# A change to a kernel

A Trainium2 kernel in raw Bass. Each change is traced through the code before it is run; then its result is given, and at the end why.

## The inputs

From the reference program:

~~~python
kernel_name = 'mk_flamingo_gated_d4_seqx_r4_c07a69'
~~~

The reference program's inputs, by name, type and shape:

~~~text
x: float32 [32, 112, 256]
ctx_1024: float32 [32, 375, 256]
mask_BxS2_bk0: bool [32, 375]
mask_BxSxS2_fk0: float32 [32, 112, 375]
mask_BxS2_bf1: bool [32, 375]
mask_BxSxS2_ik1: int32 [32, 112, 375]
g_xattn: float32 [4]
g_ffn: float32 [4]
L0_xattn_Wq: float32 [256, 256]
L0_xattn_bq: float32 [256]
L0_xattn_Wk: float32 [256, 256]
L0_xattn_bk: float32 [256]
L0_xattn_Wo: float32 [256, 256]
L0_xattn_bo: float32 [256]
L0_ffn_Wr: float32 [256, 8]
L0_ffn_norm_w: float32 [8, 256]
L0_ffn_Wg: float32 [8, 256, 512]
L0_ffn_Wu: float32 [8, 256, 512]
L0_ffn_Wd: float32 [8, 512, 256]
L0_ffn_f_norm: float32 [256]
L0_ffn_fWg: float32 [256, 128]
L0_ffn_fWu: float32 [256, 128]
L0_ffn_fWd: float32 [128, 256]
L1_ffn_ew: float32 [6, 3]
L1_ffn_act_w: float32 [6]
L1_ffn_We: float32 [20, 256, 256]
L1_ffn_be: float32 [20, 256]
L1_ffn_Wq: float32 [6, 256, 256]
L1_ffn_Wk: float32 [6, 256, 256]
L1_ffn_Wv: float32 [6, 256, 256]
L1_ffn_Wo: float32 [6, 256, 256]
L1_ffn_ln_g: float32 [256]
L1_ffn_ln_b: float32 [256]
L2_xattn_Wq: float32 [256, 256]
L2_xattn_bq: float32 [256]
L2_xattn_Wk: float32 [256, 256]
L2_xattn_bk: float32 [256]
L2_xattn_Wv: float32 [256, 256]
L2_xattn_bv: float32 [256]
L2_xattn_Wo: float32 [256, 256]
L2_xattn_bo: float32 [256]
L2_ffn_ternary_weight: int32 [256, 256]
L2_ffn_bias: float32 [256]
L2_ffn_act_scale: float32 []
L3_xattn_gamma: float32 [256]
L3_xattn_beta: float32 [256]
L3_ffn_router_w: float32 [8, 256]
L3_ffn_router_b: float32 [8]
L3_ffn_expert_weights: float32 [8, 256, 256]
~~~

## The kernel

This version passes the check below. Parts that the changes do not touch are left out, as marked.

~~~python
import concourse.bass as bass
from concourse import mybir
from itertools import count as counter
F32 = mybir.dt.float32
U32 = mybir.dt.uint32
I32 = mybir.dt.int32
U8 = mybir.dt.uint8
ALU = mybir.AluOpType
ACT = mybir.ActivationFunctionType
AX = mybir.AxisListType
B, S, D, L = 32, 112, 256, 375
P = 128
DC = D // P
KC = 3
KR = L // KC
# ... lines 16 to 151 left out
        mm = pe.matmul(k.ps[0:S, o.BIAS, D:2 * D], o.bk[:, c:c + 1].broadcast_to([P, S]), o.wq[:, c, :], start=c == 0, stop=c == DC - 1)
    mm.then_inc(o.s["columns_ready"], 1)
def first_attention(k, m, t):
    nc = k.nc
    CT, XR, AHEAD, LAG = 4, 4, 10, 3
    with nc.cleanup_on_exit():
# ... lines 158 to 164 left out
        w.ctx_t = sb(nc, "ctx_t", [P, CT, DC, L], F32)
# ... lines 166 to 171 left out
        xn = w.xn = sb(nc, "xn", [S, XR, D], F32)
        xn_t = sb(nc, "xn_t", [P, 2, DC, S], F32)
# ... lines 174 to 176 left out
        add = sb(nc, "add", [S, 2, L], F32)
# ... lines 178 to 183 left out
        XNT, Q, SCORE, PT, ATT, OUT = 0, 1, 2, 4, 5, 6
# ... lines 185 to 199 left out
        with nc.Block() as block:
# ... lines 201 to 289 left out
            def _(dve):
# ... lines 291 to 309 left out
                def mask_scores(j):
                    u, v = j % 2, j % LAG
                    dve.wait_ge(s["scores_done"], j + 1)
                    dve.wait_ge(s["masks_done"], j + 1)
                    if j >= LAG:
                        dve.wait_ge(s["probs_transposed"], j - LAG + 1)
                    dve.tensor_tensor_reduce(out=probs[:, v, :], in0=k.ps[0:S, SCORE + u, 0:L], in1=add[:, u, :], scale=1.0, scalar=BIG,
                                             op0=ALU.add, op1=ALU.min, accum_out=neg_top[:, v:v + 1]).then_inc(s["logits_done"], 1)
# ... lines 318 to 328 left out
                    dve.scalar_tensor_tensor(x, k.ps[0:S, OUT + j % 2, 0:D], gain[:, j:j + 1], x, ALU.mult, ALU.add).then_inc(s["residual_done"], 1)
# ... lines 330 to 384 left out
            def _(act):
# ... lines 386 to 430 left out
                for j in range(B + LAG):
# ... lines 432 to 449 left out
                    if j == 20:
                        act.wait_ge(m.s["shared_loaded"], 80)
                        for c in range(DC):
                            act.activation(m.fwu[:, c, :], m.fwu[:, c, :], ACT.Copy, scale=m.f_norm[:, c:c + 1]).then_inc(m.s["up_scaled"], 1)
                shared_scalars(k, t, q, act)
            @block.tensor
            def _(pe):
                def transpose_xn(j):
                    pe.wait_ge(s["normed"], j + 1)
                    if j:
                        pe.wait_ge(s["xn_t_copied"], j)
# ... lines 461 to 463 left out
                def project_q(j):
                    u = j % 2
                    pe.wait_ge(s["xn_t_copied"], j + 1)
# ... lines 467 to 484 left out
                def transpose_probs(j):
                    u = j % 2
                    pe.wait_ge(s["probs_done"], j + 1)
                    if j:
                        pe.wait_ge(s["probs_t_copied"], j)
                    for r in range(KC):
                        mm = pe.transpose(k.ps[0:KR, PT, r * S:(r + 1) * S], probs[:, j % LAG, r * KR:(r + 1) * KR], k.ident[0:S, 0:S])
                    mm.then_inc(s["probs_transposed"], 1)
                def transpose_token(b):
                    pe.wait_ge(t.s["normed"], b + 1)
                    pe.wait_ge(s["xn_t_copied"], min(b + TOKENS + 2, B))
# ... lines 496 to 512 left out
                def attend(j):
                    u = j % 2
                    if j < NB:
                        pe.wait_ge(k.ctx_first[j], 16)
                    else:
                        pe.wait_ge(ctx_loaded[j % NB], 16 * (j // NB))
                    pe.wait_ge(s["probs_t_copied"], j + 1)
                    if j:
                        pe.wait_ge(s["att_copied"], j)
                    for a in range(DC):
                        for r in range(KC):
                            mm = pe.matmul(k.ps[:, ATT, a * S:(a + 1) * S], k.ctx_sb[0:KR, j % NB, r, a * P:(a + 1) * P], probs_t[:, u, r, :],
                                           start=r == 0, stop=r == KC - 1)
                    mm.then_inc(s["att_done"], 1)
                def project_out(j):
# ... lines 528 to 531 left out
                    if j >= 2:
                        pe.wait_ge(s["residual_done"], j - 1)
# ... lines 534 to 591 left out
def first_routed_norm(k, r, act, j):
    act.wait_ge(r.shifts_done, 1)
    act.activation(r.xn[:, j, :], batch(k.x_sb, j), ACT.Identity, bias=r.shift[:, j:j + 1], scale=r.rstd[:, j:j + 1]).then_inc(r.normed, 1)
# ... lines 595 to 599 left out
        mm = pe.transpose(k.ps[:, R_XT + j % 2, a * S:(a + 1) * S], r.xn[:, j % NB, a * P:(a + 1) * P], k.ident[0:S, 0:S])
    mm.then_inc(r.transposed, 1)
def routed_copy(k, r, act, j):
    act.wait_ge(r.transposed, j + 1)
    act.activation(r.xn_t[:, :, j * S:(j + 1) * S], k.ps[:, R_XT + j % 2, 0:DC * S].rearrange("p (a t) -> p a t", a=DC), ACT.Copy).then_inc(r.xt_copied, 1)
# ... lines 605 to 609 left out
        mm = pe.matmul(k.ps[:, R_LOGITS, t * E3:(t + 1) * E3], r.xn_t[:, c, t * P:(t + 1) * P], r.rw_t[:, c, :], start=c == 0, stop=c == DC - 1)
# ... lines 611 to 638 left out
    r.xn = sb(nc, "xn", [S, NB, D], F32)
    r.xn_t = sb(nc, "xn_t", [P, DC, B * S], F32)
# ... lines 641 to 655 left out
def masked_storage(k, e):
    nc = k.nc
    e.mask_in = sb(nc, "mask_in", [S, MASKED_MR, 2, L], I32)
    e.ctx_t = sb(nc, "ctx_t", [P, MASKED_CT, DC, L], F32)
    e.gamma = sb(nc, "gamma", [S, D], F32)
    e.beta = sb(nc, "beta", [S, D], F32)
    e.ctx_t_loaded = [sem(nc, f"ctx_t{j}_loaded") for j in range(MASKED_CT)]
# ... lines 663 to 673 left out
def load_masked_ctx_t(k, e, sp, j):
    sp.dma_start(e.ctx_t[:, j % MASKED_CT, :, :], k.ctx_t_dram[j]).then_inc(e.ctx_t_loaded[j % MASKED_CT], 16)
# ... lines 676 to 685 left out
def masked_attention(k, r, e):
# ... lines 687 to 690 left out
    CT, MR, LAG, XR, AHEAD = MASKED_CT, MASKED_MR, 3, 4, 10
    with nc.cleanup_on_exit():
        xn = sb(nc, "xn", [S, XR, D], F32)
        xn_t = sb(nc, "xn_t", [P, 2, DC, S], F32)
        size = sb(nc, "size", [S, 2, L], F32)
        masked = sb(nc, "masked", [S, 1], F32)
        add = sb(nc, "add", [S, 2, L], F32)
# ... lines 698 to 703 left out
        mask_in, ctx_t, gamma, beta = e.mask_in, e.ctx_t, e.gamma, e.beta
# ... lines 705 to 708 left out
        XNT, SCORE, PT, OUT = 0, 2, 4, 6
# ... lines 710 to 715 left out
        with nc.Block() as block:
            @block.sync
            def _(sp):
# ... lines 719 to 724 left out
                sp.wait_ge(s["residual_done"], NB)
# ... lines 726 to 763 left out
            def _(dve):
                def norm(j):
# ... lines 766 to 769 left out
                    dve.tensor_scalar(xn[:, j % XR, :], batch(k.x_sb, j), e.mean_var[:, j, 0:1], e.rstd[:, j:j + 1], ALU.subtract, ALU.mult).then_inc(s["normed"], 1)
                def mask_scores(j):
                    u, v = j % 2, j % LAG
                    dve.wait_ge(s["scores_done"], j + 1)
                    dve.wait_ge(s["add_done"], j + 1)
                    if j >= 2:
                        dve.wait_ge(s["logits_done"], j - 1)
                    dve.scalar_tensor_tensor(kept[:, u, :], add[:, u, :], 0.0, k.ps[0:S, SCORE + u, 0:L], ALU.is_equal, ALU.mult).then_inc(s["kept_done"], 1)
                    dve.wait_ge(s["kept_done"], j + 1)
                    if j >= LAG:
                        dve.wait_ge(s["probs_transposed"], j - LAG + 1)
                    dve.tensor_tensor_reduce(out=probs[:, v, :], in0=kept[:, u, :], in1=add[:, u, :], scale=1.0, scalar=BIG,
                                             op0=ALU.add, op1=ALU.min, accum_out=neg_top[:, v:v + 1]).then_inc(s["logits_done"], 1)
# ... lines 783 to 793 left out
                def add_normed(j):
# ... lines 795 to 798 left out
                    dve.scalar_tensor_tensor(x, o_scaled[:, j % 2, :], gain[:, j:j + 1], x, ALU.mult, ALU.add).then_inc(s["residual_done"], 1)
# ... lines 800 to 809 left out
                for j in range(B + LAG + 1):
# ... lines 811 to 818 left out
                    if B - NB - 4 <= j < B - 4:
                        i = j - (B - NB - 4)
                        dve.wait_ge(s["residual_done"], i + 1)
# ... lines 822 to 827 left out
            def _(act):
# ... lines 829 to 836 left out
                def copy_xn(j):
# ... lines 838 to 841 left out
                    act.activation(xn_t[:, u, :, :], k.ps[:, XNT + u, 0:DC * S].rearrange("p (c q) -> p c q", c=DC), ACT.Copy,
                                   scale=-SCALE).then_inc(s["xn_t_copied"], 1)
# ... lines 844 to 848 left out
                def copy_probs_t(j):
# ... lines 850 to 853 left out
                    act.activation(probs_t[:, u, :, :], k.ps[0:KR, PT + u, 0:KC * S].rearrange("p (c q) -> p c q", c=KC), ACT.Copy).then_inc(s["probs_t_copied"], 1)
# ... lines 855 to 887 left out
            def _(pe):
                def transpose_xn(j):
                    u = j % 2
                    pe.wait_ge(s["normed"], j + 1)
                    if j >= 2:
                        pe.wait_ge(s["xn_t_copied"], j - 1)
# ... lines 894 to 896 left out
                def scores(j):
                    u = j % 2
                    pe.wait_ge(s["xn_t_copied"], j + 1)
# ... lines 900 to 905 left out
                def transpose_probs(j):
                    u = j % 2
                    pe.wait_ge(s["probs_done"], j + 1)
                    if j >= 2:
                        pe.wait_ge(s["probs_t_copied"], j - 1)
                    for r in range(KC):
                        mm = pe.transpose(k.ps[0:KR, PT + u, r * S:(r + 1) * S], probs[:, j % LAG, r * KR:(r + 1) * KR], k.ident[0:S, 0:S])
                    mm.then_inc(s["probs_transposed"], 1)
                def attend(j):
                    u = j % 2
                    if j >= NB:
                        pe.wait_ge(ctx_loaded[j % NB], 16 * (j // NB))
                    pe.wait_ge(s["probs_t_copied"], j + 1)
                    if j >= 2:
                        pe.wait_ge(s["o_centred"], j - 1)
                    for r in range(KC):
                        mm = pe.matmul(k.ps[0:S, OUT + u, 0:D], probs_t[:, u, r, :], k.ctx_sb[0:KR, j % NB, r, :], start=r == 0, stop=r == KC - 1)
                    mm.then_inc(s["att_done"], 1)
                transpose_xn(0)
                for j in range(B + LAG):
# ... lines 926 to 929 left out
                    if j == B + 1:
                        pe.wait_ge(s["xn_t_copied"], B)
# ... lines 932 to 1032 left out
def token_sizes(k, w, pool, g):
    cut = slice(g * G, (g + 1) * G)
    pool.wait_ge(w.s["vars_scaled"], GH * (g + 1))
    pool.tensor_tensor(w.r_inv[:, cut], w.var_eps[:, cut], k.half[0:S, 0:G], ALU.pow).then_inc(w.s["sizes_done"], 1)
# ... lines 1037 to 1139 left out
        mm = pe.matmul(at[:, (j + 1) * E:G * E].rearrange("p (g e) -> p g e", e=E), k.ones[0:S, 0:S],
                       t.routes[:, j, :].unsqueeze(1).broadcast_to([S, G - 1 - j, E]), start=False, stop=j == G - 2)
# ... lines 1142 to 1255 left out
def shared_scalars(k, t, q, act):
    s = q.s
    def copy(n):
        h, c = divmod(n, DC)
        act.wait_ge(s["last_transposed"], n + 1)
        act.activation(q.last_t[:, h, c, :], k.ps[:, q.XT + n % 2, 0:HS], ACT.Copy).then_inc(s["last_copied"], 1)
# ... lines 1262 to 1275 left out
def shared_products(k, w, t, q, pe, PLACES):
    s = q.s
    xr_t = t.xr_t + [q.last_t[:, h, :, :] for h in range(GH)]
    def transpose(n):
        h, c = divmod(n, DC)
        if n == 0:
            pe.wait_ge(q.free["xn_t_copied"], B)
            pe.wait_ge(t.s["xt_copied"], G * LAST)
        if n == 1:
            pe.wait_ge(q.free["q_copied"], B)
        if n >= 2:
            pe.wait_ge(s["last_copied"], n - 1)
        for i in range(HB):
            pe.wait_ge(t.s["normed"], G * LAST + h * HB + i + 1)
            mm = pe.transpose(k.ps[:, q.XT + n % 2, i * S:(i + 1) * S], t.xr[LAST][:, h * HB + i, c * P:(c + 1) * P], k.ident[0:S, 0:S])
        mm.then_inc(s["last_transposed"], 1)
# ... lines 1292 to 1307 left out
        for bank, weights, read, done in ((q.GATE, w.fwg, "gated_done", "gate_done"), (q.UP, w.fwu, "hidden_done", "up_done")):
# ... lines 1309 to 1313 left out
    def down(n):
        g, h = divmod(n, GH)
        pe.wait_ge(s["hidden_done"], n + 1)
        if n == 0:
            pe.wait_ge(q.free["residual_done"], B)
# ... lines 1319 to 1347 left out
def run_experts(k, w, net):
    nc = k.nc
    UNITS_E = CAPACITY // UR
    N = E * UNITS_E
    with nc.cleanup_on_exit():
# ... lines 1353 to 1357 left out
        rows_in = [sem(nc, f"rows{u}_in") for u in range(N)]
        rows_out = [sem(nc, f"rows{u}_out") for u in range(N)]
# ... lines 1360 to 1445 left out
                def transpose(u):
                    pe.wait_ge(rows_in[u], 16)
                    if u:
                        pe.wait_ge(s["rows_copied"], u)
                    for c in range(DC):
                        for t in range(TILES):
                            mm = pe.transpose(k.ps[:, RT + c, t * P:(t + 1) * P], rows[:, u % 2, t, c * P:(c + 1) * P], k.ident[:, :])
                    mm.then_inc(s["transposed"], 1)
# ... lines 1454 to 1486 left out
def gathered_attention(k, w, net):
# ... lines 1488 to 1490 left out
    CT, MR, LAG, XR, FR = 4, 3, 3, 4, 5
# ... lines 1492 to 1496 left out
    with nc.cleanup_on_exit():
        mask_in = sb(nc, "mask_in", [S, MR, 2, L], F32)
        ctx_t = sb(nc, "ctx_t", [P, CT, DC, L], F32)
# ... lines 1500 to 1506 left out
        xn = sb(nc, "xn", [S, XR, D], F32)
        xn_t = sb(nc, "xn_t", [P, 2, DC, S], F32)
        keep = sb(nc, "keep", [S, 2, L], F32)
        add = sb(nc, "add", [S, 2, L], F32)
# ... lines 1511 to 1517 left out
        XNT, SCORE, PT, OUT, PRODUCT, BIAS = 0, 1, 3, 4, 6, 7
# ... lines 1519 to 1528 left out
        ctx_t_loaded = [sem(nc, f"ctx_t{j}_loaded") for j in range(CT)]
        mask_loaded = [sem(nc, f"mask{j}_loaded") for j in range(MR)]
        with nc.Block() as block:
            @block.sync
            def _(sp):
# ... lines 1534 to 1537 left out
                def load_ctx_t(j):
                    if j >= CT:
                        sp.wait_ge(s["scores_done"], j - CT + 1)
                    sp.dma_start(ctx_t[:, j % CT, :, :], k.ctx_t_dram[j]).then_inc(ctx_t_loaded[j % CT], 16)
# ... lines 1542 to 1586 left out
            def _(dve):
# ... lines 1588 to 1599 left out
                def norm(j):
# ... lines 1601 to 1604 left out
                    dve.tensor_scalar(xn[:, j % XR, :], batch(k.x_sb, j), mean_var[:, j, 0:1], rstd[:, j:j + 1], ALU.subtract, ALU.mult).then_inc(s["normed"], 1)
                def mask_scores(j):
                    u, v = j % 2, j % LAG
                    dve.wait_ge(s["scores_done"], j + 1)
                    dve.wait_ge(s["keep_done"], j + 1)
                    if j >= 2:
                        dve.wait_ge(s["logits_done"], j - 1)
                    dve.scalar_tensor_tensor(kept[:, u, :], k.ps[0:S, SCORE + u, 0:L], -1.0, keep[:, u, :], ALU.add, ALU.mult).then_inc(s["kept_done"], 1)
                    dve.wait_ge(s["kept_done"], j + 1)
                    dve.wait_ge(s["add_done"], j + 1)
                    if j >= LAG:
                        dve.wait_ge(s["probs_transposed"], j - LAG + 1)
                    dve.tensor_tensor_reduce(out=probs[:, v, :], in0=kept[:, u, :], in1=add[:, u, :], scale=1.0, scalar=BIG,
                                             op0=ALU.add, op1=ALU.min, accum_out=neg_top[:, v:v + 1]).then_inc(s["logits_done"], 1)
# ... lines 1619 to 1624 left out
                def residual(j):
# ... lines 1626 to 1628 left out
                    dve.scalar_tensor_tensor(x, k.ps[0:S, OUT + j % 2, 0:D], gain[:, j:j + 1], x, ALU.mult, ALU.add).then_inc(s["residual_done"], 1)
                def next_statistics(j):
                    dve.wait_ge(s["residual_done"], j + 1)
# ... lines 1632 to 1671 left out
            def _(act):
# ... lines 1673 to 1684 left out
                def copy_xn(j):
# ... lines 1686 to 1689 left out
                    act.activation(xn_t[:, u, :, :], k.ps[:, XNT, 0:DC * S].rearrange("p (c q) -> p c q", c=DC), ACT.Copy,
                                   scale=-SCALE).then_inc(s["xn_t_copied"], 1)
# ... lines 1692 to 1696 left out
                def copy_probs_t(j):
# ... lines 1698 to 1701 left out
                    act.activation(probs_t[:, u, :, :], k.ps[0:KR, PT, 0:KC * S].rearrange("p (c q) -> p c q", c=KC), ACT.Copy,
                                   scale=k.tg[0:KR, 1:2]).then_inc(s["probs_t_copied"], 1)
# ... lines 1704 to 1728 left out
            def _(pe):
                def transpose_xn(j):
                    pe.wait_ge(s["normed"], j + 1)
                    if j >= 1:
                        pe.wait_ge(s["xn_t_copied"], j)
# ... lines 1734 to 1736 left out
                def scores(j):
                    u = j % 2
                    pe.wait_ge(s["xn_t_copied"], j + 1)
# ... lines 1740 to 1745 left out
                def transpose_probs(j):
                    pe.wait_ge(s["probs_done"], j + 1)
                    if j >= 1:
                        pe.wait_ge(s["probs_t_copied"], j)
                    for r in range(KC):
                        mm = pe.transpose(k.ps[0:KR, PT, r * S:(r + 1) * S], probs[:, j % LAG, r * KR:(r + 1) * KR], k.ident[0:S, 0:S])
                    mm.then_inc(s["probs_transposed"], 1)
                def attend(j):
                    u = j % 2
                    if j >= NB:
                        pe.wait_ge(ctx_loaded[j % NB], 16 * (j // NB))
                    pe.wait_ge(s["probs_t_copied"], j + 1)
                    if j == 0:
                        pe.wait_ge(s["products_copied"], FIRST)
                    if j >= 2:
                        pe.wait_ge(s["residual_done"], j - 1)
                    for r in range(KC):
                        mm = pe.matmul(k.ps[0:S, OUT + u, 0:D], probs_t[:, u, r, :], k.ctx_sb[0:KR, j % NB, r, :], start=r == 0, stop=r == KC - 1)
                    mm.then_inc(s["att_done"], 1)
# ... lines 1765 to 1815 left out
H2, HD2 = 16, D // 16
VW = 32
UNIT = 4
UNITS = H2 // UNIT
QSCALE = HD2 ** -0.5
PARITIES = 2
def many_headed_storage(k, m):
    nc = k.nc
    m.wq_t, m.wk_t, m.wv_t, m.wo_t = (k.ctx_sb[:, i, 0:DC, :] for i in range(4))
    m.ctx_t = [k.ctx_sb[:, i, :, :].rearrange("p r d -> p (r d)")[:, 0:DC * L].rearrange("p (c l) -> p c l", c=DC) for i in (4, 5)]
# ... lines 1826 to 1832 left out
    m.ctx_t_loaded = [sem(nc, f"ctx_t{j}_loaded") for j in range(2)]
def searched_network(k, w, m):
    nc = k.nc
    edges = searched_edges()
    with nc.cleanup_on_exit():
# ... lines 1838 to 1845 left out
        xn = sb(nc, "xn", [S, PAIR, D], F32)
# ... lines 1847 to 1858 left out
        EVEN, ODD, SCORE, PT = 0, 1, 2, 6
# ... lines 1860 to 1884 left out
        with nc.Block() as block:
            @block.sync
            def _(sp):
# ... lines 1888 to 1892 left out
                for j in range(2):
                    sp.dma_start(m.ctx_t[j], k.ctx_t_dram[j]).then_inc(m.ctx_t_loaded[j], 16)
            @block.gpsimd
            def _(pool):
                pool.memset(m.head_scale, -QSCALE).then_inc(m.s["filled"], 1)
                pool.wait_ge(m.s["filled"], 1)
                pool.affine_select(out=m.head_scale, in_=m.head_scale, compare_op=ALU.is_gt, fill=0.0,
                                   base=1, pattern=[[-HD2, P // HD2]], channel_multiplier=1).then_inc(m.s["narrowed"], 1)
                pool.wait_ge(m.s["narrowed"], 1)
                pool.affine_select(out=m.head_scale, in_=m.head_scale, compare_op=ALU.is_gt, fill=0.0,
                                   base=HD2, pattern=[[HD2, P // HD2]], channel_multiplier=-1).then_inc(m.s["narrowed"], 1)
# ... lines 1904 to 2034 left out
            def _(act):
                def copy_input(g):
                    bank = SCORE + g if g < STREAMS else EVEN
                    act.wait_ge(s["input_transposed"], g + 1)
                    act.activation(node_slot(0, g % STREAMS), k.ps[:, bank, 0:DC * PS].rearrange("p (a t) -> p a t", a=DC),
                                   ACT.Copy).then_inc(s["input_copied"], 1)
                def copy_final(g):
# ... lines 2042 to 2046 left out
                    act.activation(fin[:, g % 2, :, :], k.ps[0:S, EVEN, :].rearrange("p (b d) -> p b d", b=PAIR), ACT.Copy).then_inc(s["final_copied"], 1)
# ... lines 2048 to 2063 left out
                def copy_att(m):
# ... lines 2065 to 2067 left out
                    act.activation(att_t[:, :, :], k.ps[:, EVEN, 0:DC * PS].rearrange("p (a t) -> p a t", a=DC),
                                   ACT.Copy).then_inc(s["att_copied"], 1)
                def copy_probs_t(m, b):
# ... lines 2071 to 2073 left out
                    act.activation(probs_t[:, b, :, :].rearrange("p (o i) t -> p o (i t)", o=2),
                                   k.ps[0:S, PT:PT + 2, 0:HEADS // 2 * S], ACT.Copy).then_inc(s["probs_t_copied"], 1)
# ... lines 2076 to 2097 left out
            def _(pe):
# ... lines 2099 to 2145 left out
                def transpose_probs(m, b):
                    pe.wait_ge(s["probs_normed"], m + 1)
                    if m or b:
                        pe.wait_ge(s["probs_t_copied"], PAIR * m + b)
                    for h in range(HEADS):
                        mm = pe.transpose(k.ps[0:S, PT + h // 4, h % 4 * S:(h % 4 + 1) * S],
                                          probs[:, m % 2, h % 4, b * HQ + h // 4, :], k.ident[0:S, 0:S])
                    mm.then_inc(s["probs_transposed"], 1)
# ... lines 2154 to 2182 left out
                def attend(m):
                    pe.wait_ge(s["qh_copied"], min(m + 3, ITEMS))
                    if m:
                        pe.wait_ge(s["att_copied"], m)
                    if m + 2 in input_at:
                        pe.wait_ge(s["input_copied"], input_at[m + 2] + 1)
                    if m + 2 in final_at:
                        pe.wait_ge(s["final_copied"], final_at[m + 2] + 1)
                    for b in range(PAIR):
                        pe.wait_ge(s["probs_t_copied"], PAIR * m + b + 1)
                        for h in range(HEADS):
                            rows = slice(h % 4 * HD, (h % 4 + 1) * HD)
                            at = h // 4 * PS + b * S
                            mm = pe.matmul(k.ps[rows, EVEN, at:at + S], v[:, m % 3, b, h * HD:(h + 1) * HD], probs_t[:, b, h, :],
                                           start=True, stop=True)
                    mm.then_inc(s["att_done"], 1)
                for g in range(STREAMS):
                    transpose_input(g)
                for t in range(SLOTS):
# ... lines 2202 to 2219 left out
                    if 0 <= t - 2 < ITEMS:
                        attend(t - 2)
# ... lines 2222 to 2259 left out
def many_headed_attention(k, w, f):
    nc = k.nc
    with nc.cleanup_on_exit():
        w.pad = sb(nc, "pad", [S, B * L], U8)
        w.v = sb(nc, "v", [KR, 2, KC, H2, VW], F32)
# ... lines 2265 to 2269 left out
        xn = sb(nc, "xn", [S, 2, D], F32)
        xn_t = sb(nc, "xn_t", [P, DC, S], F32)
# ... lines 2272 to 2274 left out
        add = sb(nc, "add", [S, 2, L], F32)
        probs = sb(nc, "probs", [S, 3, UNIT, L], F32)
        neg_top = sb(nc, "neg_top", [S, 3, UNIT], F32)
        probs_t = sb(nc, "probs_t", [KR, 2, UNIT, KC, S], F32)
        inv_sum = sb(nc, "inv_sum", [S, H2], F32)
# ... lines 2280 to 2282 left out
        SCORE, PT, ATT, SMALL = 0, 4, 6, 7
        N = B * UNITS
        FIRST, LAST = -UNITS, N + UNITS + 1
        names = ("stats_done mean_done eps_added rstd_done normed bias_added mask_copied masks_done xn_transposed xn_t_copied q_done q_masked "
                 "gbo_done gbo_added gbo_ready v_wiped v_ready k_done k_copied v01_done v01_copied v2_done v2_copied scores_done logits_done probs_done head_transposed even_copied odd_copied "
                 " att_done raw_copied raw_transposed inv_done att_normed att_transposed att_t_copied out_done residual_done")
        s = {n: sem(nc, n) for n in names.split()}
        with nc.Block() as block:
            @block.sync
            def _(sp):
                sp.dma_start(w.pad[:, :], k.inputs["mask_BxS2_bf1"].rearrange("(a b) k -> a (b k)", a=1).partition_broadcast(S)).then_inc(w.pad_loaded, 16)
                for j in range(2, B):
# ... lines 2295 to 2300 left out
                    sp.dma_start(w.ctx_t[j % 2], k.ctx_t_dram[j]).then_inc(w.ctx_t_loaded[j % 2], 16)
            @block.gpsimd
            def _(pool):
                for j in range(B):
# ... lines 2305 to 2313 left out
                    pool.tensor_scalar(xn[:, u, :], x, mean_var[:, u, 0:1], rstd[:, u:u + 1], ALU.subtract, ALU.mult).then_inc(s["normed"], 1)
                    if j >= 2:
                        pool.wait_ge(s["logits_done"], (j - 1) * H2)
# ... lines 2317 to 2333 left out
            def _(dve):
# ... lines 2335 to 2340 left out
                def mask_q(j):
                    dve.wait_ge(s["q_done"], j + 1)
                    if j == 0:
                        dve.wait_ge(w.s["scale_ready"], 1)
                    for a in range(DC):
# ... lines 2346 to 2358 stand in the diff
                    dve.wait_ge(s["head_transposed"], UNIT * n + h + 1)
                    if n >= 2:
                        dve.wait_ge(s["att_done"], n - 1)
                    dve.tensor_copy(probs_t[:, n % 2, h, :, :].rearrange("p r t -> p (r t)"), k.ps[0:KR, PT, 0:KC * S]).then_inc(s["even_copied"], 1)
                def norm_att(j):
                    raw = k.ps[0:S, SMALL, :].rearrange("p (h e) -> p h e", h=H2)
                    dve.wait_ge(s["raw_transposed"], j + 1)
                    dve.reciprocal(inv_sum[:, :], raw[:, :, HD2]).then_inc(s["inv_done"], 1)
# ... lines 2367 to 2369 left out
                    half = H2 // DC
                    for a in range(DC):
                        heads = slice(a * half, (a + 1) * half)
                        ins = dve.tensor_tensor(att[:, a * P:(a + 1) * P].rearrange("p (h r e) -> p r h e", h=UNIT, r=2),
                                                raw[:, heads, 0:HD2].rearrange("p (r h) e -> p r h e", r=2),
                                                inv_sum[:, heads].rearrange("p (r h) -> p r h", r=2).unsqueeze(3).broadcast_to([S, 2, UNIT, HD2]),
                                                ALU.mult)
                    ins.then_inc(s["att_normed"], 1)
                def residual(j):
# ... lines 2379 to 2381 left out
                    dve.scalar_tensor_tensor(x, k.ps[0:S, SMALL, 0:D], k.tg[0:S, 2:3], x, ALU.mult, ALU.add).then_inc(s["residual_done"], 1)
# ... lines 2383 to 2386 left out
                for u in range(2):
                    dve.memset(w.v[:, u, :, :, :], 0.0).then_inc(s["v_wiped"], 1)
                    dve.wait_ge(s["v_wiped"], u + 1)
                    dve.memset(w.v[:, u, :, :, HD2:HD2 + 1], 1.0).then_inc(s["v_ready"], 1)
                    if u == 0:
                        dve.wait_ge(w.s["rows_loaded"], 64)
                        dve.wait_ge(s["gbo_done"], 1)
                        dve.tensor_tensor(w.gbo, k.ps[0:S, ATT, 0:D], w.gbo, ALU.add).then_inc(s["gbo_added"], 1)
                        dve.wait_ge(s["gbo_added"], 1)
                        dve.tensor_scalar(w.gbo, w.gbo, k.tg[0:S, 2:3], None, ALU.mult).then_inc(s["gbo_ready"], 1)
# ... lines 2397 to 2413 stand in the diff
                        dve.wait_ge(s["residual_done"], j - 2)
                        ternary_statistics(k, f, dve, j - 3)
                    if u == 1 and j == 6:
                        dve.wait_ge(f.s["rows_loaded"], 48)
                        dve.tensor_scalar(f.scale[:, :], f.scale[:, :], 1e-5, None, ALU.max).then_inc(f.s["scale_cut"], 1)
# ... lines 2419 to 2422 left out
            def _(act):
                def exp(n, half):
                    u = n % 3
                    for h in range(2 * half, 2 * half + 2):
                        act.wait_ge(s["logits_done"], UNIT * n + h + 1)
                        act.activation(probs[:, u, h, :], probs[:, u, h, :], ACT.Exp, bias=neg_top[:, u, h:h + 1], scale=-1.0).then_inc(s["probs_done"], 1)
                def copy_odd(n, h):
                    act.wait_ge(s["head_transposed"], UNIT * n + h + 1)
                    if n >= 2:
                        act.wait_ge(s["att_done"], n - 1)
# ... lines 2433 to 2439 stand in the diff
                def copy_v01(j):
                    act.wait_ge(s["v01_done"], j + 1)
                    if j < 2:
                        act.wait_ge(s["v_ready"], j + 1)
                    if j >= 2:
                        act.wait_ge(s["att_done"], (j - 1) * UNITS)
                    act.activation(w.v[:, j % 2, 0:2, :, 0:HD2], k.ps[0:KR, SMALL, :].rearrange("p (r h e) -> p r h e", r=2, h=H2), ACT.Copy).then_inc(s["v01_copied"], 1)
                def copy_v2(j):
# ... lines 2448 to 2454 stand in the diff
                def copy_att_t(j):
                    act.wait_ge(s["att_transposed"], j + 1)
                    act.activation(att_t[:, :, :], k.ps[:, SMALL, 0:DC * S].rearrange("p (a t) -> p a t", a=DC), ACT.Copy).then_inc(s["att_t_copied"], 1)
                for n in range(FIRST, LAST):
                    j, u = divmod(n, UNITS)
                    if 0 <= n - 1 < N:
# ... lines 2461 to 2484 stand in the diff
                    j, u = divmod(n, UNITS)
                    a, parity = divmod(u, PARITIES)
                    pe.wait_ge(s["q_masked"], j + 1)
                    pe.wait_ge(s["k_copied"], DC * (j + 1))
                    if n:
                        pe.wait_ge(s["logits_done"], UNIT * n)
                    for h in range(UNIT):
# ... lines 2492 to 2494 left out
                def attend(n):
                    j, u = divmod(n, UNITS)
                    a, parity = divmod(u, PARITIES)
                    pe.wait_ge(s["v01_copied"], j + 1)
                    pe.wait_ge(s["v2_copied"], j + 1)
                    pe.wait_ge(s["even_copied"], 2 * n + 2)
                    pe.wait_ge(s["odd_copied"], 2 * n + 2)
                    if n == 0:
                        pe.wait_ge(s["gbo_ready"], 1)
                    if u == 0 and j:
                        pe.wait_ge(s["raw_copied"], j)
                    for r in range(KC):
                        for h in range(UNIT):
                            mm = pe.matmul(k.ps[h * VW:(h + 1) * VW, ATT, u * S:(u + 1) * S], w.v[:, j % 2, r, 8 * a + 2 * h + parity, :],
                                           probs_t[:, n % 2, h, r, :], start=r == 0, stop=r == KC - 1)
                    mm.then_inc(s["att_done"], 1)
                def transpose_probs(n, half):
                    for h in range(2 * half, 2 * half + 2):
                        pe.wait_ge(s["probs_done"], UNIT * n + h + 1)
                        if 2 * n + half:
                            pe.wait_ge(s["odd_copied" if h % 2 else "even_copied"], 2 * n + half)
                        for r in range(KC):
                            mm = pe.transpose(k.ps[0:KR, PT + h % 2, r * S:(r + 1) * S], probs[:, n % 3, h, r * KR:(r + 1) * KR], k.ident[0:S, 0:S])
                        mm.then_inc(s["head_transposed"], 1)
                def project_out(j):
                    pe.wait_ge(s["att_t_copied"], j + 1)
                    if j + 2 < B:
                        pe.wait_ge(s["v01_copied"], j + 3)
                    for c in range(DC):
                        mm = pe.matmul(k.ps[0:S, SMALL, 0:D], att_t[:, c, :], w.wo_t[:, c, :], start=c == 0, stop=c == DC - 1)
# ... lines 2525 to 2539 stand in the diff
                        pe.wait_ge(w.ctx_t_loaded[j % 2], 16 * (j // 2 + 1))
                        pe.wait_ge(s["xn_t_copied"], j + 1)
                        if j:
                            pe.wait_ge(s["v2_copied"], j)
                    else:
                        pe.wait_ge(s["q_masked"], j + 1)
                    for c in range(DC):
                        mm = pe.matmul(k.ps[:, SMALL, 0:L], w.wk_t[:, c, a * P:(a + 1) * P], w.ctx_t[j % 2][:, c, :], start=c == 0, stop=c == DC - 1)
                    mm.then_inc(s["k_done"], 1)
                def project_q(j):
                    pe.wait_ge(s["k_copied"], DC * j + 1)
                    for a in range(DC):
                        for c in range(DC):
                            mm = pe.matmul(k.ps[:, SMALL, a * S:(a + 1) * S], w.wq_t[:, c, a * P:(a + 1) * P], xn_t[:, c, :], start=c == 0, stop=c == DC - 1)
                    mm.then_inc(s["q_done"], 1)
                def transpose_raw(j):
                    pe.wait_ge(s["raw_copied"], j + 1)
                    pe.wait_ge(s["k_copied"], DC * min(j + 3, B))
                    pe.wait_ge(s["v2_copied"], min(j + 2, B))
                    if j >= 1:
                        pe.wait_ge(s["residual_done"], j)
                    for u in range(UNITS):
                        mm = pe.transpose(k.ps[0:S, SMALL, u * P:(u + 1) * P], att_raw[:, u, :], k.ident[:, :])
                    mm.then_inc(s["raw_transposed"], 1)
                def transpose_att(j):
                    pe.wait_ge(s["att_normed"], j + 1)
                    for a in range(DC):
                        mm = pe.transpose(k.ps[:, SMALL, a * S:(a + 1) * S], att[:, a * P:(a + 1) * P], k.ident[0:S, 0:S])
                    mm.then_inc(s["att_transposed"], 1)
                def project_v01(j):
# ... lines 2570 to 2572 left out
                    for r in range(2):
                        for c in range(DC):
                            mm = pe.matmul(k.ps[0:KR, SMALL, r * D:(r + 1) * D], w.ctx_t[j % 2][:, c, r * KR:(r + 1) * KR], w.wv_t[:, c, :],
# ... lines 2576 to 2578 left out
                pe.wait_ge(w.s["bv_spread"], 1)
                for c in range(DC):
                    mm = pe.matmul(k.ps[0:S, ATT, 0:D], w.bv_wide[:, c, :], w.wo_t[:, c, :], start=c == 0, stop=c == DC - 1)
                mm.then_inc(s["gbo_done"], 1)
                for n in range(FIRST, LAST):
# ... lines 2584 to 2589 stand in the diff
                        project_k(j + 1, 0)
                    if u == 2 and j + 1 < B:
# ... lines 2592 to 2601 stand in the diff
                        transpose_xn(j + 1)
                    if u == 1 and j + 1 < B:
                        project_q(j + 1)
                    if u == 2 and 0 <= j - 1 < B:
# ... lines 2606 to 2613 stand in the diff
    nc = k.nc
    PAIRS = B // 2
    AHEAD = 6
    XT, OUT, OUTS = 0, 2, 4
    with nc.cleanup_on_exit():
        names = ("normed clipped rounded transposed copied masked guarded out_done residual_done")
# ... lines 2620 to 2625 left out
        with nc.Block() as block:
# ... lines 2627 to 2647 left out
            def _(act):
# ... lines 2649 to 2656 left out
                def copy(p):
# ... lines 2658 to 2660 left out
                    act.activation(steps_t[:, p % 3, :], k.ps[:, XT + p % 2, 0:2 * DC * S], ACT.Copy, scale=f.scale[:, :]).then_inc(s["copied"], 1)
                pipeline(PAIRS, [(normalise, 0), (copy, 2)])
            @block.vector
            def _(dve):
# ... lines 2665 to 2681 left out
                def residual(p):
                    x = k.x_sb[:, 2 * p:2 * p + 2, :]
                    dve.wait_ge(s["out_done"], p + 1)
                    dve.scalar_tensor_tensor(x, k.ps[0:S, OUT + p % OUTS, :].rearrange("p (u d) -> p u d", u=2), k.tg[0:S, 6:7], x,
                                             ALU.mult, ALU.add).then_inc(s["residual_done"], 1)
                for t in range(PAIRS + 2):
# ... lines 2688 to 2700 left out
                    if PAIRS - 2 <= t < PAIRS:
                        p = t - PAIRS + 2
                        dve.wait_ge(s["residual_done"], p + 1)
# ... lines 2704 to 2706 left out
            def _(pe):
                def transpose(p):
                    pe.wait_ge(s["rounded"], p + 1)
                    if p >= 2:
                        pe.wait_ge(s["copied"], p - 1)
                    for u in range(2):
                        for a in range(DC):
                            at = (u * DC + a) * S
                            mm = pe.transpose(k.ps[:, XT + p % 2, at:at + S], whole[:, p % 2, u, a * P:(a + 1) * P], k.ident[0:S, 0:S])
                    mm.then_inc(s["transposed"], 1)
                def add_bias(p):
                    if p == 0:
                        pe.wait_ge(f.s["rows_loaded"], 48)
                    if p >= OUTS:
                        pe.wait_ge(s["residual_done"], p - OUTS + 1)
# ... lines 2722 to 2732 left out
def routed_layer(k, r):
    nc = k.nc
    with nc.cleanup_on_exit():
        xn, xn_t = r.xn, r.xn_t
# ... lines 2737 to 2756 left out
        with nc.Block() as block:
# ... lines 2758 to 2770 left out
            def _(dve):
# ... lines 2772 to 2778 left out
                def norm(j):
# ... lines 2780 to 2782 left out
                    dve.tensor_scalar(xn[:, j % XN, :], batch(k.x_sb, j), r.mean_var[:, j, 0:1], r.rstd[:, j:j + 1], ALU.subtract, ALU.mult).then_inc(r.normed, 1)
# ... lines 2784 to 2925 left out
        k.ident = sb(nc, "ident", [P, P], F32)
# ... lines 2927 to 2929 left out
        k.half = sb(nc, "half", [P, 16], F32)
# ... lines 2931 to 2943 left out
        k.ps = nc.alloc_psum_tensor("ps", [P, 8, 512], F32)
# ... lines 2945 to 2982 left out
ROW = 768
# ... lines 2984 to 3006 left out
def kernel(**inputs):
# ... lines 3008 to 3021 left out
    ctx_t = _by_row(_np.asarray(inputs["ctx_1024"]).transpose(0, 2, 1)).reshape(B, DC, P, L).transpose(0, 2, 1, 3).reshape(B, P, DC * L)
    ctx_t = _np.ascontiguousarray(_np.pad(ctx_t, ((0, 0), (0, 0), (0, ROW - DC * L))))
# ... lines 3024 to 3033 left out
~~~

## The check

Each version is built for the chip and then run in the instruction-level simulator with its race detector on. The run must end, and the outputs must be finite and agree with the reference within bounds. A version can fail by a data race, a semaphore race, a deadlock, NaN or inf, wrong values, a read of memory that it has not written, or a refusal by the build. The simulator fills memory that was never written with NaN and refuses most reads of bytes that still belong to an earlier tile.

## Change 1, to the kernel above

~~~diff
--- before.py
+++ after.py
@@ -2346,13 +2346,13 @@
                         ins = dve.scalar_tensor_tensor(q_t[:, j % 2, a, :, :], k.ps[:, SMALL, a * S:(a + 1) * S].unsqueeze(1).broadcast_to([P, PARITIES, S]),
                                                        w.bq[:, a:a + 1], w.q_scale.unsqueeze(2).broadcast_to([P, PARITIES, S]), ALU.add, ALU.mult)
                     ins.then_inc(s["q_masked"], 1)
-                def mask_scores(n):
+                def mask_scores(n, half):
                     j, u = n // UNITS, n % 3
                     dve.wait_ge(s["scores_done"], n + 1)
                     dve.wait_ge(s["masks_done"], j + 1)
                     if n >= 3:
                         dve.wait_ge(s["head_transposed"], UNIT * (n - 2))
-                    for h in range(UNIT):
+                    for h in range(2 * half, 2 * half + 2):
                         dve.tensor_tensor_reduce(out=probs[:, u, h, :], in0=k.ps[0:S, SCORE + h, 0:L], in1=add[:, j % 2, :], scale=1.0, scalar=BIG,
                                                  op0=ALU.add, op1=ALU.min, accum_out=neg_top[:, u, h:h + 1]).then_inc(s["logits_done"], 1)
                 def copy_even(n, h):
@@ -2397,17 +2397,19 @@
                 for n in range(FIRST, LAST):
                     j, u = divmod(n, UNITS)
                     if 0 <= n < N:
-                        mask_scores(n)
+                        mask_scores(n, 0)
+                    if 0 <= n - 2 < N:
+                        copy_even(n - 2, 0)
+                    if 0 <= n < N:
+                        mask_scores(n, 1)
                     if u == 0 and 0 <= j - 2 < B:
                         residual(j - 2)
                     if 0 <= n - 2 < N:
-                        copy_even(n - 2, 0)
+                        copy_even(n - 2, 2)
                     if u == 1 and j + 1 < B:
                         mask_q(j + 1)
                     if u == 2 and 0 <= j - 1 < B:
                         norm_att(j - 1)
-                    if 0 <= n - 2 < N:
-                        copy_even(n - 2, 2)
                     if u == 3 and j + 3 < B:
                         statistics(j + 3)
                     if u == 3 and 0 <= j - 3 < EARLY:
@@ -2433,7 +2435,7 @@
                     act.activation(probs_t[:, n % 2, h, :, :].rearrange("p r t -> p (r t)"), k.ps[0:KR, PT + 1, 0:KC * S], ACT.Copy).then_inc(s["odd_copied"], 1)
                 def copy_xn(j):
                     act.wait_ge(s["xn_transposed"], j + 1)
-                    act.activation(xn_t[:, :, :], k.ps[:, SMALL, D:D + DC * S].rearrange("p (a t) -> p a t", a=DC), ACT.Copy).then_inc(s["xn_t_copied"], 1)
+                    act.activation(xn_t[:, :, :], k.ps[:, SMALL, 0:DC * S].rearrange("p (a t) -> p a t", a=DC), ACT.Copy).then_inc(s["xn_t_copied"], 1)
                 def copy_k(j, a):
                     act.wait_ge(s["k_done"], DC * j + a + 1)
                     act.activation(k_t[:, j % 2, a, :], k.ps[:, SMALL, 0:L], ACT.Identity, bias=w.bk[:, a:a + 1]).then_inc(s["k_copied"], 1)
@@ -2448,7 +2450,7 @@
                     act.wait_ge(s["v2_done"], j + 1)
                     if j + 1 < B:
                         act.wait_ge(s["xn_transposed"], j + 2)
-                    act.activation(w.v[:, j % 2, 2, :, 0:HD2], k.ps[0:KR, SMALL, 0:D].rearrange("p (h e) -> p h e", h=H2), ACT.Copy).then_inc(s["v2_copied"], 1)
+                    act.activation(w.v[:, j % 2, 2, :, 0:HD2], k.ps[0:KR, SMALL, D:2 * D].rearrange("p (h e) -> p h e", h=H2), ACT.Copy).then_inc(s["v2_copied"], 1)
                 def copy_raw(j):
                     act.wait_ge(s["att_done"], (j + 1) * UNITS)
                     act.activation(att_raw[:, :, :], k.ps[:, ATT, 0:UNITS * S].rearrange("p (u t) -> p u t", u=UNITS), ACT.Copy).then_inc(s["raw_copied"], 1)
@@ -2461,24 +2463,24 @@
                         exp(n - 1, 1)
                     if 0 <= n < N:
                         exp(n, 0)
+                    if 0 <= n - 2 < N:
+                        copy_odd(n - 2, 1)
+                    if u == 2 and 0 <= j - 1 < B:
+                        copy_raw(j - 1)
                     if u == 1 and j + 1 < B:
                         copy_k(j + 1, 0)
                     if u == 2 and j + 1 < B:
                         copy_k(j + 1, 1)
-                    if u == 2 and 0 <= j - 1 < B:
-                        copy_raw(j - 1)
                     if u == 3 and 0 <= j - 1 < B:
                         copy_att_t(j - 1)
                     if 0 <= n - 2 < N:
-                        copy_odd(n - 2, 1)
+                        copy_odd(n - 2, 3)
                     if u == 0 and 0 <= j < B:
                         copy_v2(j)
                     if u == 0 and j + 1 < B:
                         copy_xn(j + 1)
                     if u == 3 and j + 1 < B:
                         copy_v01(j + 1)
-                    if 0 <= n - 2 < N:
-                        copy_odd(n - 2, 3)
             @block.tensor
             def _(pe):
                 def scores(n):
@@ -2525,15 +2527,15 @@
                     mm.then_inc(s["out_done"], 1)
                 def project_v2(j):
                     pe.wait_ge(s["v01_copied"], j + 1)
-                    if j >= 2:
-                        pe.wait_ge(s["residual_done"], j - 1)
                     for c in range(DC):
-                        mm = pe.matmul(k.ps[0:KR, SMALL, 0:D], w.ctx_t[j % 2][:, c, 2 * KR:3 * KR], w.wv_t[:, c, :], start=c == 0, stop=c == DC - 1)
+                        mm = pe.matmul(k.ps[0:KR, SMALL, D:2 * D], w.ctx_t[j % 2][:, c, 2 * KR:3 * KR], w.wv_t[:, c, :], start=c == 0, stop=c == DC - 1)
                     mm.then_inc(s["v2_done"], 1)
                 def transpose_xn(j):
                     pe.wait_ge(s["normed"], j + 1)
+                    if j >= 3:
+                        pe.wait_ge(s["residual_done"], j - 2)
                     for a in range(DC):
-                        mm = pe.transpose(k.ps[:, SMALL, D + a * S:D + (a + 1) * S], xn[:, j % 2, a * P:(a + 1) * P], k.ident[0:S, 0:S])
+                        mm = pe.transpose(k.ps[:, SMALL, a * S:(a + 1) * S], xn[:, j % 2, a * P:(a + 1) * P], k.ident[0:S, 0:S])
                     mm.then_inc(s["xn_transposed"], 1)
                 def project_k(j, a):
                     if a == 0:
@@ -2584,6 +2586,10 @@
                     j, u = divmod(n, UNITS)
                     if 0 <= n < N:
                         scores(n)
+                    if 0 <= n - 3 < N:
+                        attend(n - 3)
+                    if 0 <= n - 2 < N:
+                        transpose_probs(n - 2, 0)
                     if u == 0 and 0 <= j - 2 < B:
                         project_out(j - 2)
                     if u == 1 and j + 1 < B:
@@ -2592,10 +2598,8 @@
                         project_k(j + 1, 1)
                     if u == 3 and 0 <= j - 1 < B:
                         transpose_att(j - 1)
-                    if 0 <= n - 3 < N:
-                        attend(n - 3)
                     if 0 <= n - 2 < N:
-                        transpose_probs(n - 2, 0)
+                        transpose_probs(n - 2, 1)
                     if u == 0 and 0 <= j < B:
                         project_v2(j)
                     if u == 0 and j + 1 < B:
@@ -2606,8 +2610,6 @@
                         transpose_raw(j - 1)
                     if u == 3 and j + 1 < B:
                         project_v01(j + 1)
-                    if 0 <= n - 2 < N:
-                        transpose_probs(n - 2, 1)
 MAX_INT = 127.0
 ROUND = 1.5 * 2.0 ** 23
 def ternary_layer(k, f, e, r):
~~~

### Trace

1. The hunks in order, without judgement.
   - `mask_scores(n, half)` now does two heads per call: banks `SCORE + h`, `probs`, `neg_top`, `logits_done`.
   - The Vector loop becomes `mask_scores(n, 0)`, `copy_even(n - 2, 0)`, `mask_scores(n, 1)`, `residual(j - 2)`, `copy_even(n - 2, 2)`, `mask_q`, `norm_att`.
   - `copy_xn` reads SMALL 0:224 instead of 256:480.
   - `copy_v2` reads SMALL 256:512 instead of 0:256.
   - The Scalar loop moves `copy_odd(n - 2, 1)`, `copy_raw` and `copy_odd(n - 2, 3)` earlier.
   - `project_v2` writes SMALL 256:512 and loses its `residual_done` wait.
   - `transpose_xn` writes SMALL 0:224 and gains `residual_done >= j - 2` for j >= 3.
   - The Tensor loop moves `attend(n - 3)` and both `transpose_probs` halves earlier.

2. Do the split `mask_scores` calls preserve counts? Half 0 does heads 0 and 1, half 1 does heads 2 and 3. `logits_done` still reaches 4n+4 after both, in head order. `exp(n, 0)` needs 4n+2, which half 0 supplies. `scores(n + 1)` needs 4(n+1), which half 1 supplies. The slot wait `head_transposed >= 4(n - 2)` covers all heads of tile n-3, whose probs slot is reused. Counts agree.

3. Can the interleaving deadlock? Take n=8 (j=2, u=0).
   - Tensor runs `scores(8)` after `logits_done` 32, then `attend(5)`, which needs `even_copied` and `odd_copied` 12, given in iteration 7. `transpose_probs(6, 0)` needs copy counts 12 and `exp(6, 0)`, all earlier.
   - Vector then does `mask_scores(8, 0)`, `copy_even(6, 0)` (count 13) and `mask_scores(8, 1)`. Scalar does `exp(7, 1)`, `exp(8, 0)`, `copy_odd(6, 1)` (count 13).
   - Tensor `project_out(0)` needs `att_t_copied` 1 from Scalar iteration 7 and `v01_copied` 3, also from iteration 7. `transpose_probs(6, 1)` needs both counts at 13.
   - Vector `residual(0)` follows `project_out(0)`, and `copy_even(6, 2)` follows `transpose_probs(6, 1)`. No cycle.

4. The other phases.
   - At u=1, `project_k(j + 1, 0)` needs `xn_t_copied` j+2 and `v2_copied` j+1, both from Scalar at u=0.
   - At u=2, `copy_raw(j - 1)` needs `att_done` 4j, now met by `attend(4j - 1)` early in that Tensor iteration. `project_k(j + 1, 1)` needs `mask_q` from u=1, and `transpose_raw` comes after both copies.
   - At u=3, `transpose_att` precedes `copy_att_t` and follows `norm_att` from u=2.
   - At n=-4, `transpose_xn(0)` has no residual wait and needs none. The tail drops items by their bounds. The deadlock question closes.

5. Are the new SMALL columns safe as bytes? `project_v01(j)` fills 0:512, and `project_v2(j)` waits `v01_copied >= j + 1` before overwriting 256:512. `transpose_xn(j + 1)` writes 0:224 after `residual_done >= j - 1`, which counts residuals 0 to j-2. That is exactly the reader of the last `project_out`. `project_k(j + 1, 0)` writes 0:375 across both, after `xn_t_copied` and `v2_copied`. At the end, `transpose_raw` waits `v2_copied >= min(j + 2, B)`. No overlapping bytes are left unordered, and 256 columns end exactly at the 512-column bank limit.

6. Is the bank itself still exclusive? SMALL is bank 7. The Trainium skill's PSUM page says two engines on one bank and quadrant collide even at disjoint columns, and that the guard must be by bank × quadrant and not by address. The rule therefore has to be tested for `project_v2` against `residual`, whose separating wait was removed.

7. Follow n=8. `residual(0)` is Vector reading `k.ps[0:S, SMALL, 0:D]`, partitions 0-111. `project_v2(2)` is Tensor writing `k.ps[0:KR, SMALL, D:2 * D]`, partitions 0-124, with the same four quadrants touched.
   - After `project_out(0)` increments `out_done` to 1, Tensor continues with `transpose_probs(6, 1)`. Its waits are `probs_done` 27 and 28, and `even_copied` and `odd_copied` 13.
   - `even_copied` 13 comes from `copy_even(6, 0)`, which on the Vector queue is before `mask_scores(8, 1)` and before `residual(0)`. It says nothing about the residual.
   - `project_v2(2)` then waits only `v01_copied >= 3`, already true since iteration 7.
   - So once `out_done` is 1, `residual(0)` and `project_v2(2)` have no path between them in either direction. Before the change, `residual_done >= j - 1` (1 for j=2) stood in between.

8. Could another wait order them indirectly? The next Tensor wait on the residual is in `transpose_xn(3)`, `residual_done >= 1`, issued after `project_v2(2)`. In the other direction, `residual(0)` is shown by its role as the reader of `out_done`; its waits are in left-out lines. An added wait on `v2_done` there is not visible, and the diff does not alter that body. Before the change such a wait would have closed a cycle with `residual_done` in `project_v2`, so it cannot be there. The pair stays unordered for j from 2 to 31.

9. Does timing keep them apart? After `copy_even(6, 0)`, Vector still has two 375-column reductions before the residual, while Tensor has six 112-column transposes before two 256-column matmuls. The matmuls may finish first on one schedule, but nothing holds that, and a delayed Scalar copy shifts them into the residual.

10. Remaining accesses. `copy_v2(j)` waits `xn_transposed >= j + 2` for j+1 < B, so it follows both `transpose_xn` and, through it, the residual. That wait guarded disjoint columns of the bank before the change too. At j=31 the wait is absent, so Scalar's `copy_v2(31)` reads bank 7 with no order against Vector's `residual(29)`. The PSUM page counts read against read as a collision also. `copy_xn` follows `copy_v2` on Scalar and waits for the transposes. PT and ATT keep their copy and `raw_copied` waits.

11. Weighing. The queue rearrangement is free of deadlock, and every byte of SMALL has an ordered owner. The removed wait leaves Tensor's `project_v2(j)` and Vector's `residual(j - 2)` unordered in bank 7, first at j=2, with the j=31 read pair second. The forecast is a PSUM bank conflict reported as a race. The doubt is whether the detector reports pairs with disjoint columns that do not meet in simulated time.

Verdict before the run: it fails with a data race (chance of passing: 29 in 100).

### Result

The version failed with a data race.

~~~text
PsumBankConflict: PSUM bank conflict (core 0): PE WRITE(ps) and the earlier DVE READ(ps) both use PSUM bank 7, partitions 0-31, and nothing orders them: the earlier instruction is DVE instruction #1985 and engine PE is only synchronized with DVE instructions through #1980.
Prior Instruction I-22223 : DVE TensorScalarPtr wait:S[out_done_481]>=1 out=[dt.float32@x_sb_0_set:[[8192, 112], [1, 256]]] in=[dt.float32@ps_set+3584:[[4096, 112], [1, 256]], dt.float32@tg_8_set+2:[[8, 112], [1, 1]], dt.float32@x_sb_0_set:[[8192, 112], [1, 256]]] op0=AluOpType.mult reverse0=False op1=AluOpType.add reverse1=False apply_transpose=False is_tensor_scalar_addr=False is_scalar_tensor_tensor=True is_tensor_tensor_scan=False negate_second_output=False  update:S[residual_done_482]++1
Current Instruction I-27398 :  PE Matmult wait:S[v01_copied_465]>=3 out=[dt.float32@ps_set+3840:[[4096, 125], [1, 256]]] in=[dt.float32@ctx_sb_1_set+1536:[[6144, 128], [1, 256]], dt.float32@ctx_sb_1_set+3322:[[6144, 128], [1, 125]]] start_tensor_calc=True stop_tensor_calc=False tile_size=(128, 128) tile_position=(0, 0) 
~~~

## Trying a fix

Step 7 found this fault. The message's PE write at `ps_set+3840`, waiting only on `v01_copied` >= 3, is `project_v2(2)`. The earlier DVE #1985, reading `ps_set+3584` after `out_done` >= 1, is `residual(0)`. The repair must restore the removed `residual_done` wait.

~~~diff
--- before.py
+++ after.py
@@ -2528,4 +2528,6 @@
                 def project_v2(j):
                     pe.wait_ge(s["v01_copied"], j + 1)
+                    if j >= 2:
+                        pe.wait_ge(s["residual_done"], j - 1)
                     for c in range(DC):
                         mm = pe.matmul(k.ps[0:KR, SMALL, D:2 * D], w.ctx_t[j % 2][:, c, 2 * KR:3 * KR], w.wv_t[:, c, :], start=c == 0, stop=c == DC - 1)
~~~

The wait puts `residual(j - 2)` before `project_v2(j)`. At j=31 `copy_v2(31)` follows through `v2_done`, which also closes the read pair of step 10. The new risk is a cycle: `residual(j - 2)` needs `project_out(j - 2)`, and `transpose_probs(n - 2, 1)` needs `copy_even(n - 2, 0)`, which precedes the residual, so none appears. The columns stay swapped and the queues rearranged. What remains is a fault in left-out lines, such as the waits of `project_v01`. Chance of passing: 90 in 100.

The patched version passed the check.

The run confirms that ordering `residual(j - 2)` before `project_v2(j)` cures the fault; the patched version was not run on a chip. The patch gives up the overlap of that pair, but keeps the column swap and the new queue order. `transpose_xn(j + 1)` now repeats the count `residual_done` >= j - 1 that `project_v2(j)` has already awaited on Tensor. That duplicate could go, though no run tested its removal alone. The words "must restore" above are too strong: the rule asks for an order between the two accesses in either direction, and the removed wait is one way to give it, the only one that was run.

## Why change 1 failed

The rule is the PSUM page's: guard by bank × quadrant, not by address. Before the change, the wait on `residual_done` in `project_v2` supplied that guard. Moving its columns did not replace it, since `SMALL` stays one bank.

A run on a chip could go wrong: the page measured a Tensor write against a Vector read at disjoint columns as `PSUM_COLLISION` with wrong read data when they overlap in time.

The trace in hindsight. Step 7 decided it: it named exactly the message's pair, and its counts agree with the code.

Step 5's "No overlapping bytes are left unordered" rests partly on left-out waits, among them those of `project_v01`. Step 8 inferred the hidden waits of `residual`; the message prints only `out_done` >= 1 on that instruction. The doubt in step 11 is settled for the columns: the detector reports disjoint columns of one bank. The message does not say whether the two accesses met in simulated time.

Step 10's second fault, `copy_v2(31)` against `residual(29)`, is not shown by the run. The patched version lacks it, because `project_v2(31)` there waits for `residual_done` 30 and `copy_v2(31)` waits for `v2_done` 32.

To carry over. When a change drops a wait between two engines' accesses to PSUM, reads and writes alike, check by bank and quadrant, whichever columns they use, that some other path still orders them. A wait put on a later instruction of the writer's queue does not cover the earlier write.
